# A change to a kernel

A Trainium2 kernel in Tile for eight cores. Each change is traced through the code before it is run; then its result is given, and at the end why.

## The inputs

From the reference program:

~~~python
kernel_name = 'mk_prb_d1_jaxref_r8_17d8d5'
_drawn_inputs = setup_float32
def setup_float32(seed: int=0):
    np.random.seed(seed)
    _w = jnp.asarray
    def _L0_attn_setup():
        import jax, jax.numpy as jnp
        import numpy as np
        D_MODEL = 128
        NUM_HEADS = 16
        D_HEAD = 64
        N_CTX = 256
        BATCH = 4
        NEG_INF = -10000000000.0
        key = jax.random.key(0)
        k1, k2, k3, k4, k5 = jax.random.split(key, 5)
        s = 1.0 / np.sqrt(D_MODEL).astype(np.float32)
        x = jax.random.normal(k1, (BATCH, N_CTX, D_MODEL), dtype=jnp.float32)
        W_K = jax.random.normal(k2, (NUM_HEADS, D_HEAD, D_MODEL), dtype=jnp.float32) * s
        W_Q = jax.random.normal(k3, (NUM_HEADS, D_HEAD, D_MODEL), dtype=jnp.float32) * s
        W_V = jax.random.normal(k4, (NUM_HEADS, D_HEAD, D_MODEL), dtype=jnp.float32) * s
        W_O = jax.random.normal(k5, (D_MODEL, NUM_HEADS * D_HEAD), dtype=jnp.float32) * s
        return {'x': x, 'W_K': W_K, 'W_Q': W_Q, 'W_V': W_V, 'W_O': W_O}
    _L0_attn_in = _L0_attn_setup()
    def _L0_ffn_setup():
        import jax, jax.numpy as jnp
        import numpy as np
        NUM_EXPERTS_TOTAL = 9
        TOP_K = 2
        key = jax.random.key(0)
        k0, k1, k2, k3, k4 = jax.random.split(key, 5)
        B, S, H, I = (2, 256, 128, 352)
        E = NUM_EXPERTS_TOTAL
        x = jax.random.normal(k0, (B, S, H), dtype=jnp.float32)
        Wr = jax.random.normal(k1, (H, E), dtype=jnp.float32) * 0.02
        Wg = jax.random.normal(k2, (E, H, I), dtype=jnp.float32) * 0.02
        Wu = jax.random.normal(k3, (E, H, I), dtype=jnp.float32) * 0.02
        Wd = jax.random.normal(k4, (E, I, H), dtype=jnp.float32) * 0.02
        return {'x': x, 'Wr': Wr, 'Wg': Wg, 'Wu': Wu, 'Wd': Wd}
    _L0_ffn_in = _L0_ffn_setup()
    _d = {'L0_attn_x': _L0_attn_in['x'], 'L0_attn_W_K': _L0_attn_in['W_K'], 'L0_attn_W_Q': _L0_attn_in['W_Q'], 'L0_attn_W_V': _L0_attn_in['W_V'], 'L0_attn_W_O': _L0_attn_in['W_O'], 'L0_ffn_Wr': _L0_ffn_in['Wr'], 'L0_ffn_Wg': _L0_ffn_in['Wg'], 'L0_ffn_Wu': _L0_ffn_in['Wu'], 'L0_ffn_Wd': _L0_ffn_in['Wd']}
    _x0 = _d['L0_attn_x']
    _d['L0_attn_x'] = jax.random.normal(jax.random.fold_in(jax.random.key(0), 1), (2, 1024, 128), dtype=_x0.dtype)
    del _x0
    return _d
def setup_float32(seed=0):
    import zlib
    import numpy as np
    out = dict(_drawn_inputs(seed))
    spreads = {}
    factors = {'L0_ffn_Wr': 8.0, 'L0_ffn_Wg': 8.0, 'L0_ffn_Wu': 8.0, 'L0_ffn_Wd': 8.0}
    for name, (base, spread) in spreads.items():
        noise = np.random.default_rng([zlib.crc32(name.encode()), seed]).standard_normal(out[name].shape)
        drawn = base * np.exp(spread * noise) if base else spread * noise
        out[name] = jnp.asarray(drawn.astype(out[name].dtype))
    for name, factor in factors.items():
        out[name] = (out[name] * factor).astype(out[name].dtype)
    return out
def setup_inputs():
    return {k: jnp.asarray(v).astype(jnp.bfloat16) for k, v in setup_float32(0).items()}
~~~

## The kernel

This version passes the check below.

~~~python
from concourse import bass, mybir
from concourse.libnrt import (
    PhysicalAddress,
    get_dma_mask_from_physical,
    logical_to_physical_core_id,
)
F32 = mybir.dt.float32
BF = mybir.dt.bfloat16
I32 = mybir.dt.int32
U32 = mybir.dt.uint32
AF = mybir.ActivationFunctionType
ALU = mybir.AluOpType
AX = mybir.AxisListType
ET = mybir.EngineType
CORES = 8
GROUP = 4
NE = 9
INTER = 352
N_PRE = 3
LAG = 2
SCORE_BOUND4 = 236.0
def input_shard_spec():
    heads = ("core_b", "hbm")
    return {
        "L0_attn_x": ("core_a", None, None),
        "L0_attn_W_K": (heads, None, None),
        "L0_attn_W_Q": (heads, None, None),
        "L0_attn_W_V": (heads, None, None),
        "L0_attn_W_O": (None, heads),
    }
def _engines(src, dst, want, taken):
    free = get_dma_mask_from_physical(src, dst) & ~taken
    mine = [e for e in range(16) if free >> e & 1][:want]
    assert len(mine) == want
    return sum(1 << e for e in mine)
def _chip(arm):
    rank = arm.logical % CORES
    base = arm.logical - rank
    phys = [
        logical_to_physical_core_id((base + k) % 128, arm.node_id_4, trn_type="TRN2")
        for k in range(CORES)
    ]
    assert phys[rank] == arm.pa.phys
    return rank, phys
def kernel(tc, ins, outs):
    with tc.manual_schedule(engines={ET.PE, ET.Activation, ET.DVE, ET.Pool}):
        _body(tc, ins, outs)
def _body(tc, ins, outs):
    nc = tc.nc
    x, wk, wq, wv, wo = (ins["L0_attn_" + k] for k in ("x", "W_K", "W_Q", "W_V", "W_O"))
    wr, wg, wu, wd = (ins["L0_ffn_" + k] for k in ("Wr", "Wg", "Wu", "Wd"))
    out = outs[0]
    units = [("p", e, None) for e in range(NE)] + [
        ("q", e, e + 1 if e + 1 < NE else None) for e in range(0, NE, 2)
    ]
    cw_d = nc.dram_tensor("cw_d", [NE, 256], BF)
    with (
        tc.sbuf_pool(name="cst", bufs=1) as cst,
        tc.sbuf_pool(name="wrk", bufs=3) as wrk,
        tc.sbuf_pool(name="ptp", bufs=5) as ptp,
        tc.psum_pool(name="ps_s", bufs=2) as ps_s,
        tc.psum_pool(name="ps_z", bufs=2) as ps_z,
        tc.psum_pool(name="ps_m", bufs=2) as ps_m,
        tc.collective(
            replica_groups=[list(range(CORES))],
            shared_outs=[
                (recv := cst.tile([128, GROUP, 256], BF, name="recv"))[:],
                (gath := cst.tile([128, CORES, 256], BF, name="gath"))[:],
            ],
            sems=2,
        ) as cc,
    ):
        xs = cst.tile([128, 8, 128], BF, name="xs")
        xflat = x[0]
        wqs = cst.tile([128, 2, 128], BF, name="wqs")
        wks = cst.tile([128, 2, 128], BF, name="wks")
        wvs = cst.tile([128, 2, 128], BF, name="wvs")
        wos = cst.tile([128, 256], BF, name="wos")
        def load_x(eng, h):
            eng.dma_start(
                out=xs[:, 4 * h : 4 * h + 4, :],
                in_=xflat[512 * h : 512 * h + 512, :].rearrange("(p t) d -> p t d", p=128),
            )
        def load_w(eng, s, w):
            eng.dma_start(out=s[:], in_=w.rearrange("(i j) h d -> (j h) i d", j=2))
        load_x(nc.sync, 0)
        load_w(nc.scalar, wqs, wq)
        load_w(nc.sync, wks, wk)
        load_x(nc.scalar, 1)
        load_w(nc.sync, wvs, wv)
        nc.sync.dma_start(out=wos[:], in_=wo[:, :])
        pid = nc.sync.partition_id()
        xm = cst.tile([128, 2, 128], BF, name="xm")
        nc.sync.dma_start(
            out=xm[:],
            in_=xflat[bass.ds((pid % GROUP) * 256, 256), :].rearrange("(p t) d -> p t d", p=128),
        )
        wrs = cst.tile([128, NE], BF, name="wrs")
        nc.sync.dma_start(out=wrs[:], in_=wr[:, :])
        wgs = cst.tile([128, NE, INTER], BF, name="wgs")
        nc.sync.dma_start(out=wgs[:], in_=wg.rearrange("e d i -> d e i"))
        wus = cst.tile([128, NE, INTER], BF, name="wus")
        nc.sync.dma_start(out=wus[:], in_=wu.rearrange("e d i -> d e i"))
        wds = cst.tile([128, NE, 3, 128], BF, name="wds")
        nc.sync.dma_start(
            out=wds[:, :, 0:2, :], in_=wd[:, 0:256, :].rearrange("e (p c) h -> p e c h", c=2)
        )
        nc.sync.dma_start(
            out=wds[0:96, :, 2, :], in_=wd[:, 256:352, :].rearrange("e p h -> p e h")
        )
        nc.scalar.preload_act_table_set("natural_log_exp_and_others")
        wtile = cst.tile([128, 512], BF, name="wtile")
        nc.vector.memset(wtile[:], 0.0)
        cwp = cst.tile([128, 2, 128], BF, name="cwp")
        nc.vector.memset(cwp[:], 0.0)
        ident = cst.tile([128, 128], BF, name="ident")
        nc.gpsimd.memset(ident[:], 1.0)
        nc.gpsimd.affine_select(
            out=ident[:], in_=ident[:], pattern=[[1, 128]], compare_op=ALU.is_equal,
            fill=0.0, base=0, channel_multiplier=-1,
        )
        eps = cst.tile([128, 1], F32, name="eps")
        nc.gpsimd.memset(eps[:], 1e-5)
        ones_b = cst.tile([128, 128], BF, name="ones_b")
        nc.gpsimd.memset(ones_b[:], 1.0 / 128.0)
        ones_f = cst.tile([128, 1], F32, name="ones_f")
        nc.gpsimd.memset(ones_f[:], 1.0)
        vaug = cst.tile([128, 8, 4, 65], BF, name="vaug")
        nc.gpsimd.memset(vaug[:, :, :, 64:65], 1.0)
        iota9 = cst.tile([128, NE], F32, name="iota9")
        nc.gpsimd.iota(iota9[:], pattern=[[1, NE]], base=0, channel_multiplier=0,
                       allow_small_or_imprecise_dtypes=True)
        def warm(n):
            for _ in range(n):
                wp = ps_z.tile([128, 512], F32, name="z")
                nc.tensor.matmul(wp[:], lhsT=wtile[:, 0:128], rhs=wtile[:], start=True, stop=True)
        wqkT = cst.tile([128, 2, 2, 128], BF, name="wqkT")
        wvoT = cst.tile([128, 2, 2, 128], BF, name="wvoT")
        wvT, woT = wvoT[:, 0], wvoT[:, 1]
        xnT = cst.tile([128, 1024], BF, name="xnT")
        st = cst.tile([128, 10, 6], F32, name="st")
        mv = cst.tile([128, 10, 2], F32, name="mv")
        rstd = cst.tile([128, 10], F32, name="rstd")
        xn = cst.tile([128, 8, 128], BF, name="xn")
        QT = cst.tile([128, 2, 1024], BF, name="QT")
        KT = cst.tile([128, 2, 1024], BF, name="KT")
        def stats(src, k0, k1, base):
            for t in range(k0, k1):
                nc.vector.bn_stats(st[:, t, :], src[:, t - base, :])
        def aggr(k0, k1):
            for t in range(k0, k1):
                nc.vector.bn_aggr(mv[:, t, :], st[:, t, :])
        def inv_std(k0, k1):
            nc.scalar.activation(rstd[:, k0:k1], mv[:, k0:k1, 1], AF.Ln, bias=eps[:])
            nc.scalar.activation(rstd[:, k0:k1], rstd[:, k0:k1], AF.Exp, scale=-0.5)
        def normed(eng, dst, src, k):
            eng.tensor_scalar(
                out=dst, in0=src, scalar1=mv[:, k, 0:1], scalar2=rstd[:, k : k + 1],
                op0=ALU.subtract, op1=ALU.mult,
            )
        def project(h, i, qk, eng):
            cols = slice(512 * h, 512 * h + 512)
            pp = ps_m.tile([128, 512], F32, name="m")
            nc.tensor.matmul(pp[:], lhsT=wqkT[:, qk, i, :], rhs=xnT[:, cols], start=True, stop=True)
            dst = (QT, KT)[qk]
            if eng is nc.scalar:
                eng.copy(dst[:, i, cols], pp[:])
            else:
                eng.tensor_copy(dst[:, i, cols], pp[:])
        def values(kb):
            pp = ps_m.tile([128, 2, 256], F32, name="m")
            for u in range(2):
                nc.tensor.matmul(
                    pp[:, u, :], lhsT=xnT[:, 128 * (kb + u) : 128 * (kb + u) + 128],
                    rhs=wvT.rearrange("p a b -> p (a b)"), start=True, stop=True,
                )
            nc.vector.tensor_copy(
                vaug[:, kb : kb + 2, :, 0:64], pp[:].rearrange("p u (h d) -> p u h d", d=64)
            )
        warm(4)
        pw = ps_m.tile([128, 2, 2, 128], BF, name="m")
        for k, w in enumerate((wqs, wks)):
            for i in range(2):
                nc.tensor.transpose(pw[:, k, i, :], w[:, i, :], ident[:])
        mm = ps_s.tile([128, 2, 512], F32, name="s")
        for i in range(2):
            for j in range(2):
                r = slice(64 * j, 64 * j + 64)
                nc.tensor.matmul(mm[:, j, 128 * i : 128 * i + 128], lhsT=wqs[r, i, :], rhs=wks[r, i, :],
                                 start=True, stop=True)
        stats(xs, 0, 4, 0)
        aggr(0, 4)
        inv_std(0, 4)
        nc.scalar.copy(wqkT[:], pw[:])
        mb = cst.tile([128, 2, 256], BF, name="mb")
        nc.scalar.copy(mb[:], mm[:, :, 0:256])
        stats(xs, 4, 7, 0)
        warm(2)
        normed(nc.gpsimd, xn[:, 3, :], xs[:, 3, :], 3)
        for t in range(3):
            normed(nc.vector, xn[:, t, :], xs[:, t, :], t)
        stats(xs, 7, 8, 0)
        aggr(4, 8)
        pt = ps_m.tile([128, 512], F32, name="m")
        for t in range(4):
            nc.tensor.matmul(pt[:].rearrange("d (p t) -> d t p", t=4)[:, t, :], lhsT=xn[:, t, :], rhs=ident[:],
                             start=True, stop=True)
        nc.scalar.copy(xnT[:, 0:256], pt[:, 0:256])
        nc.vector.tensor_copy(xnT[:, 256:512], pt[:, 256:512])
        gg = ps_s.tile([128, 2, 512], F32, name="s")
        for i in range(2):
            for j in range(2):
                m_h = mb[:, j, 128 * i : 128 * i + 128]
                nc.tensor.matmul(gg[:, j, 128 * i : 128 * i + 128], lhsT=m_h, rhs=m_h, start=True, stop=True)
        inv_std(4, 8)
        for t in range(4, 8):
            normed(nc.gpsimd, xn[:, t, :], xs[:, t, :], t)
        g4 = cst.tile([128, 4], F32, name="g4")
        junk = cst.tile([128, 128], BF, name="junk")
        def square(k):
            i, j = divmod(k, 2)
            nc.scalar.activation(junk[:], gg[:, j, 128 * i : 128 * i + 128], AF.Square,
                                 accum_out=g4[:, k : k + 1])
        square(0)
        project(0, 0, 0, nc.scalar)
        project(0, 0, 1, nc.vector)
        for k in range(1, 4):
            square(k)
        pv = ps_m.tile([128, 2, 2, 128], BF, name="m")
        for i in range(2):
            nc.tensor.transpose(pv[:, 0, i, :], wvs[:, i, :], ident[:])
        for i in range(2):
            nc.tensor.transpose(pv[:, 1, i, :], wos[:, 128 * i : 128 * i + 128], ident[:])
        nc.vector.tensor_copy(wvoT[:], pv[:])
        warm(1)
        zn = cst.tile([128, 8, 256], BF, name="zn")
        zT = cst.tile([128, 2, 1024], BF, name="zT")
        op = cst.tile([128, GROUP, 2, 128], BF, name="op")
        def project_a(c):
            pt = ps_m.tile([128, 2, 256], BF, name="m")
            for u in range(2):
                for i in range(2):
                    nc.tensor.transpose(pt[:, i, 128 * u : 128 * u + 128],
                                        zn[:, 2 * c + u, 128 * i : 128 * i + 128], ident[:])
            nc.vector.tensor_copy(zT[:, :, 256 * c : 256 * c + 256], pt[:])
        def project_b(c):
            po = ps_m.tile([128, 2, 128], F32, name="m")
            for t in range(2):
                for i in range(2):
                    nc.tensor.matmul(
                        po[:, t, :],
                        lhsT=zT[:, i, 256 * c : 256 * c + 256].rearrange("h (p t) -> h t p", t=2)[:, t, :],
                        rhs=woT[:, i, :], start=i == 0, stop=i == 1,
                    )
            nc.vector.tensor_copy(op[:, c, :, :], po[:])
        def scores(qg, hp, kb):
            q0 = max(512 * qg, 128 * kb)
            n = 512 * qg + 512 - q0
            sp = ps_s.tile([128, 2, 512], F32, name="s")
            for j in range(2):
                r = slice(64 * j, 64 * j + 64)
                nc.tensor.matmul(sp[:, j, 0:n], lhsT=KT[r, hp, 128 * kb : 128 * kb + 128],
                                 rhs=QT[r, hp, q0 : q0 + n], start=True, stop=True)
            pt = ptp.tile([128, 2, 512], BF, name="pt")
            nc.scalar.activation(pt[:, :, 0:n], sp[:, :, 0:n], AF.Exp, scale=0.125)
            if 128 * kb >= 512 * qg:
                nc.gpsimd.affine_select(
                    out=pt[:, :, 0:128], in_=pt[:, :, 0:128], pattern=[[0, 2], [1, 128]],
                    compare_op=ALU.is_ge, fill=0.0, base=0, channel_multiplier=-1,
                )
            return pt, q0
        zps = {}
        def weigh(qg, hp, kb, pt, q0):
            if kb == 0:
                zps[qg, hp] = [ps_z.tile([128, 2, 2, 65], F32, name="z") for _ in range(2)]
            zp = zps[qg, hp]
            for qt in range(q0 // 128, 4 * qg + 4):
                w = qt - 4 * qg
                for j in range(2):
                    nc.tensor.matmul(
                        zp[w // 2][:, w % 2, j, :],
                        lhsT=pt[:, j, 128 * qt - q0 : 128 * qt - q0 + 128],
                        rhs=vaug[:, kb, 2 * hp + j, :],
                        start=kb == 0 and w % 2 == 0 and j == 0,
                        stop=kb == qt and w % 2 == 1 and j == 1,
                        skip_group_check=True,
                    )
            if kb >= 4 * qg and kb % 2:
                v = kb % 4 // 2
                rs = wrk.tile([128, 2, 2, 1], F32, name="rs")
                nc.vector.reciprocal(rs[:], zp[v][:, :, :, 64:65])
                qt = 4 * qg + 2 * v
                nc.vector.tensor_tensor(
                    out=zn[:, qt : qt + 2, 128 * hp : 128 * hp + 128].rearrange("p a (j d) -> p a j d", d=64),
                    in0=zp[v][:, :, :, 0:64],
                    in1=rs[:].to_broadcast([128, 2, 2, 64]),
                    op=ALU.mult,
                )
        okf = cst.tile([1, 4], F32, name="okf")
        oki = cst.tile([1, 1], I32, name="oki")
        def bound():
            g1 = ps_m.tile([128, 512], F32, name="m")
            nc.tensor.matmul(g1[0:1, 0:4], lhsT=ones_f[:], rhs=g4[:], start=True, stop=True)
            nc.vector.tensor_scalar(out=okf[:], in0=g1[0:1, 0:4], scalar1=SCORE_BOUND4, scalar2=None, op0=ALU.is_le)
            nc.vector.tensor_reduce(out=oki[:], in_=okf[:], axis=AX.X, op=ALU.min)
        def second_half():
            pt = ps_m.tile([128, 512], F32, name="m")
            for t in range(4):
                nc.tensor.matmul(pt[:].rearrange("d (p t) -> d t p", t=4)[:, t, :], lhsT=xn[:, 4 + t, :], rhs=ident[:],
                             start=True, stop=True)
            nc.vector.tensor_copy(xnT[:, 512:1024], pt[:])
        xmT = cst.tile([128, 2, 128], F32, name="xmT")
        wrc = cst.tile([128, NE], F32, name="wrc")
        lp = {}
        mx = cst.tile([128, 2, 8], F32, name="mx")
        ix = cst.tile([128, 2, 8], U32, name="ix")
        ixf = cst.tile([128, 2, 2], F32, name="ixf")
        dl = cst.tile([128, 2, 1], F32, name="dl")
        w2 = cst.tile([128, 2, 2], F32, name="w2")
        ex = cst.tile([128, 2, 1], F32, name="ex")
        den = cst.tile([128, 2, 1], F32, name="den")
        cw = cst.tile([128, 2, NE], F32, name="cw")
        c2 = cst.tile([128, 2, NE], F32, name="c2")
        xnm = cst.tile([128, 2, 128], BF, name="xnm")
        xmn = cst.tile([128, 256], BF, name="xmn")
        cwT = cst.tile([128, 256], BF, name="cwT")
        cwb = cst.tile([128, NE, 256], BF, name="cwb")
        xe = cst.tile([128, NE, 256], BF, name="xe")
        def route0():
            pt = ps_m.tile([128, 2, 128], BF, name="m")
            for t in range(2):
                nc.tensor.transpose(pt[:, t, :], xm[:, t, :], ident[:])
            nc.vector.tensor_copy(xmT[:], pt[:])
            mu = ps_m.tile([128, NE], F32, name="m")
            nc.tensor.matmul(mu[:], lhsT=ones_b[:], rhs=wrs[:], start=True, stop=True)
            nc.vector.tensor_tensor(out=wrc[:], in0=wrs[:], in1=mu[:], op=ALU.subtract)
        def route1():
            lp[0] = ps_m.tile([128, 2, NE], F32, name="m")
            for t in range(2):
                nc.tensor.matmul(lp[0][:, t, :], lhsT=xmT[:, t, :], rhs=wrc[:], start=True, stop=True)
            for t in range(2):
                nc.vector.max(mx[:, t, :], lp[0][:, t, :])
            for t in range(2):
                nc.vector.max_index(ix[:, t, :], mx[:, t, :], lp[0][:, t, :])
            nc.gpsimd.tensor_sub(dl[:], mx[:, :, 1:2], mx[:, :, 0:1])
            nc.gpsimd.tensor_copy(ixf[:], ix[:, :, 0:2])
        def route_m():
            stats(xm, 8, 10, 8)
            aggr(8, 10)
            inv_std(8, 10)
        def route2():
            for t in range(2):
                nc.scalar.activation(ex[:, t, :], dl[:, t, :], AF.Exp, scale=rstd[:, 8 + t : 9 + t])
            nc.gpsimd.tensor_scalar(out=den[:], in0=ex[:], scalar1=1.0, scalar2=None, op0=ALU.add)
            for t in range(2):
                normed(nc.vector, xnm[:, t, :], xm[:, t, :], 8 + t)
            nc.vector.reciprocal(w2[:, :, 0:1], den[:])
            nc.gpsimd.tensor_mul(w2[:, :, 1:2], ex[:], w2[:, :, 0:1])
            for t in range(2):
                for k, dst in ((0, cw), (1, c2)):
                    nc.gpsimd.tensor_scalar(out=dst[:, t, :], in0=iota9[:], scalar1=ixf[:, t, k : k + 1],
                                            scalar2=w2[:, t, k : k + 1], op0=ALU.is_equal, op1=ALU.mult)
            nc.gpsimd.tensor_add(cwp[:, :, 0:NE], cw[:], c2[:])
        def route3():
            pt = ps_m.tile([128, 2, 128], BF, name="m")
            for t in range(2):
                nc.tensor.transpose(pt[:, t, :], xnm[:, t, :], ident[:])
            nc.vector.tensor_copy(xmn[:], pt[:].rearrange("p a b -> p (a b)"))
        def route4():
            pt = ps_m.tile([128, 2, 128], BF, name="m")
            for t in range(2):
                nc.tensor.transpose(pt[:, t, :], cwp[:, t, :], ident[:])
            nc.vector.tensor_copy(cwT[0:NE, :], pt[0:NE].rearrange("p a b -> p (a b)"))
            nc.sync.dma_start(out=cw_d[:, :], in_=cwT[0:NE, :])
            nc.sync.dma_start(
                out=cwb[:], in_=cw_d[:, :].rearrange("(o e) t -> o e t", o=1).to_broadcast([128, NE, 256])
            )
        def gated(e0, e1):
            nc.gpsimd.tensor_tensor(
                out=xe[:, e0:e1, :], in0=cwb[:, e0:e1, :],
                in1=xmn[:].rearrange("p (o t) -> p o t", o=1).to_broadcast([128, e1 - e0, 256]), op=ALU.mult,
            )
        S, V, DV = nc.scalar, nc.vector, nc.vector
        fill = {
            0: [lambda: values(0), lambda: values(2)],
            1: [lambda: project(0, 1, 0, V), lambda: project(0, 1, 1, V)],
            2: [second_half, bound],
            3: [route_m, route0],
            4: [lambda: project(1, 0, 0, V), route1],
            5: [route2],
            6: [route3],
            7: [],
            8: [route4],
            9: [lambda: project(1, 0, 1, V)],
            10: [lambda: values(4)],
            11: [lambda: values(6)],
            12: [lambda: project_a(0), lambda: project(1, 1, 0, V)],
            13: [lambda: project_b(0)],
            14: [lambda: project(1, 1, 1, V), lambda: project_a(1)],
            15: [lambda: project_b(1)],
            16: [lambda: gated(0, 2)],
            17: [lambda: gated(2, 4)],
            18: [lambda: gated(4, 6)],
            19: [lambda: gated(6, 8)],
            20: [lambda: gated(8, 9)],
        }
        steps = [(qg, hp, kb) for qg in range(2) for hp in range(2) for kb in range(4 * qg + 4)]
        live = []
        for k, s in enumerate(steps):
            live.append(s + scores(*s))
            for f in fill.get(k, []):
                f()
            if len(live) > LAG:
                weigh(*live.pop(0))
        def cols(w, e, c):
            if c == 2:
                return w[:, e, 256:352]
            return w[:, e, 0:256].rearrange("d (p c) -> d c p", c=2)[:, c, :]
        def members(unit):
            kind, a, b = unit
            if kind == "p":
                return 128, [(a, 0), (a, 1)]
            return 96, [(a, 2)] + ([(b, 2)] if b is not None else [])
        def first(dst, unit, w, rhs):
            rows, mem = members(unit)
            for k, (e, c) in enumerate(mem):
                nc.tensor.matmul(dst[0:rows, 256 * k : 256 * k + 256], lhsT=cols(w, e, c), rhs=rhs(e),
                                 start=True, stop=True)
            return rows, 256 * len(mem)
        hid = {}
        def hidden(n_u):
            unit = units[n_u]
            pgu = ps_s.tile([128, 2, 512], F32, name="s")
            rows, n = first(pgu[:, 0, :], unit, wgs, lambda e: xmn[:])
            first(pgu[:, 1, :], unit, wus, lambda e: xe[:, e, :])
            gs = wrk.tile([128, 512], BF, name="gs")
            nc.scalar.activation(gs[0:rows, 0:n], pgu[0:rows, 0, 0:n], AF.Silu)
            hs = cst.tile([128, 512], BF, name="hs%d" % n_u)
            nc.vector.tensor_tensor(out=hs[0:rows, 0:n], in0=gs[0:rows, 0:n], in1=pgu[0:rows, 1, 0:n], op=ALU.mult)
            hid[n_u] = hs
        weigh(*live.pop(0))
        hidden(0)
        project_a(2)
        weigh(*live.pop(0))
        project_b(2)
        hidden(1)
        project_a(3)
        hidden(2)
        project_b(3)
        ok = nc.values_load(oki[0:1, 0:1], min_val=0, max_val=1)
        with tc.If(ok < 1, preferred_fallthrough_block=False):
            causal = cst.tile([128, 128], F32, name="causal")
            nc.gpsimd.memset(causal[:], 3.0e38)
            nc.gpsimd.affine_select(
                out=causal[:], in_=causal[:], pattern=[[-1, 128]], compare_op=ALU.is_ge,
                fill=-3.0e38, base=0, channel_multiplier=1,
            )
            for qt in range(8):
                for hh in range(4):
                    r = slice(64 * (hh % 2), 64 * (hh % 2) + 64)
                    n = 128 * qt + 128
                    sp = ps_s.tile([128, 1024], F32, name="s")
                    for k0 in range(0, n, 512):
                        k1 = min(n, k0 + 512)
                        nc.tensor.matmul(sp[:, k0:k1], lhsT=QT[r, hh // 2, 128 * qt : 128 * qt + 128],
                                         rhs=KT[r, hh // 2, k0:k1], start=True, stop=True)
                    nc.vector.tensor_tensor(out=sp[:, n - 128 : n], in0=sp[:, n - 128 : n], in1=causal[:], op=ALU.min)
                    nc.vector.tensor_scalar(out=sp[:, 0:n], in0=sp[:, 0:n], scalar1=0.125, scalar2=None, op0=ALU.mult)
                    mxr = wrk.tile([128, 1], F32, name="mxr")
                    nc.vector.reduce_max(mxr[:], sp[:, 0:n], axis=AX.X)
                    ngm = wrk.tile([128, 1], F32, name="ngm")
                    nc.vector.tensor_scalar(out=ngm[:], in0=mxr[:], scalar1=-1.0, scalar2=None, op0=ALU.mult)
                    pb = wrk.tile([128, 1024], BF, name="pb")
                    rsum = wrk.tile([128, 1], F32, name="rsum")
                    nc.scalar.activation(pb[:, 0:n], sp[:, 0:n], AF.Exp, bias=ngm[:], accum_out=rsum[:])
                    rin = wrk.tile([128, 1], F32, name="rin")
                    nc.vector.reciprocal(rin[:], rsum[:])
                    pT = wrk.tile([128, 8, 128], BF, name="pT")
                    tp = ps_m.tile([128, 8, 128], BF, name="m")
                    for kb in range(qt + 1):
                        nc.tensor.transpose(tp[:, kb, :], pb[:, 128 * kb : 128 * kb + 128], ident[:])
                    nc.vector.tensor_copy(pT[:, 0 : qt + 1, :], tp[:, 0 : qt + 1, :])
                    zz = ps_z.tile([128, 64], F32, name="z")
                    for kb in range(qt + 1):
                        nc.tensor.matmul(zz[:], lhsT=pT[:, kb, :], rhs=vaug[:, kb, hh, 0:64],
                                         start=kb == 0, stop=kb == qt)
                    nc.vector.tensor_scalar(out=zn[:, qt, 64 * hh : 64 * hh + 64], in0=zz[:], scalar1=rin[:],
                                            scalar2=None, op0=ALU.mult)
                if qt % 2:
                    project_a(qt // 2)
                    project_b(qt // 2)
        for arm in tc.SwitchCoreId([ET.Pool], n=512):
            rank, phys = _chip(arm)
            b = rank // GROUP
            taken, sends = 0, []
            for c in range(GROUP):
                dst = phys[GROUP * b + c]
                m = _engines(phys[rank], dst, 4, taken)
                taken |= m
                pa = PhysicalAddress.from_phys(dst)
                sends.append(bass.RemoteDMATransfer(
                    dma_engine_mask=m, srcs=[op[:, c, :, :].rearrange("p t d -> p (t d)")],
                    dsts=[bass.Dst(recv[:, rank % GROUP, :], rid=arm.pa.rid, pnc=pa.pnc, write_sem=cc.sems[0].sem)],
                ))
            cc.remote_dma_fused(sends)
        cc.wait_inc(cc.sems[0], 16, acquire=[recv[:]])
        acc = [ps_z.tile([128, 128], F32, name="z") for _ in range(2)]
        def down(n_u, stop):
            rows, mem = members(units[n_u])
            hs = hid[n_u]
            for k, (e, c) in enumerate(mem):
                for t in range(2):
                    nc.tensor.matmul(
                        acc[t][:], lhsT=hs[0:rows, 256 * k + 128 * t : 256 * k + 128 * t + 128],
                        rhs=wds[0:rows, e, c, :], start=False, stop=stop and k == len(mem) - 1,
                    )
        for t in range(2):
            nc.tensor.matmul(acc[t][:], lhsT=ident[:], rhs=xm[:, t, :], start=True, stop=False)
        last = len(units) - 1
        for n_u in range(N_PRE, len(units)):
            hidden(n_u)
            if n_u == N_PRE:
                for m in range(N_PRE - 2):
                    down(m, False)
            if n_u == 9:
                for s in range(GROUP):
                    for t in range(2):
                        nc.tensor.matmul(acc[t][:], lhsT=ident[:], rhs=recv[:, s, 128 * t : 128 * t + 128],
                                         start=False, stop=False)
            down(n_u - 2, False)
        down(last - 1, False)
        down(last, True)
        res = cst.tile([128, 256], BF, name="res")
        nc.vector.tensor_copy(res[:, 0:128], acc[0][:])
        nc.scalar.copy(res[:, 128:256], acc[1][:])
        for arm in tc.SwitchCoreId([ET.Pool, ET.SP], n=512):
            rank, phys = _chip(arm)
            masks = [get_dma_mask_from_physical(p, phys[0]) for p in phys]
            pa = PhysicalAddress.from_phys(phys[0])
            cc.remote_dma(gath[:, rank, :], res[:], remote_sem=cc.sems[1], pid=pa.pnc,
                          routing_id=arm.pa.rid, dma_engine_mask=masks[rank])
            if rank == 0:
                cc.wait_inc(cc.sems[1], sum(bin(m).count("1") for m in masks), acquire=[gath[:]])
                nc.sync.dma_start(
                    out=out.rearrange("b (c p t) d -> p (b c) (t d)", c=GROUP, t=2), in_=gath[:]
                )
~~~

## The check

Each version is built for the chip and then run in the instruction-level simulator with its race detector on. The run must end, and the outputs must be finite and agree with the reference within bounds. A version can fail by a data race, a semaphore race, a deadlock, NaN or inf, wrong values, a read of memory that it has not written, or a refusal by the build. The simulator fills memory that was never written with NaN and refuses most reads of bytes that still belong to an earlier tile. Tile gives a tile its slot at its first write; tiles of one tag take their slots in the order in which the code first writes them, while other ready work may be reordered; a deadlock over slots is found when the kernel is built.

## Change 1, to the kernel above

~~~diff
--- before.py
+++ after.py
@@ -16,7 +16,7 @@
 GROUP = 4
 NE = 9
 INTER = 352
-N_PRE = 3
+N_PRE = 2
 LAG = 2
 SCORE_BOUND4 = 236.0
 def input_shard_spec():
@@ -201,18 +201,21 @@
             normed(nc.vector, xn[:, t, :], xs[:, t, :], t)
         stats(xs, 7, 8, 0)
         aggr(4, 8)
-        pt = ps_m.tile([128, 512], F32, name="m")
+        pts = [ps_z.tile([128, 256], F32, name="z") for _ in range(2)]
         for t in range(4):
-            nc.tensor.matmul(pt[:].rearrange("d (p t) -> d t p", t=4)[:, t, :], lhsT=xn[:, t, :], rhs=ident[:],
-                             start=True, stop=True)
-        nc.scalar.copy(xnT[:, 0:256], pt[:, 0:256])
-        nc.vector.tensor_copy(xnT[:, 256:512], pt[:, 256:512])
+            for u in range(2):
+                nc.tensor.matmul(pts[u][:].rearrange("d (p t) -> d t p", t=4)[:, t, :], lhsT=xn[:, t, :],
+                                 rhs=ident[:, 64 * u : 64 * u + 64], start=True, stop=True)
+        nc.scalar.copy(xnT[:, 0:256], pts[0][:])
+        nc.vector.tensor_copy(xnT[:, 256:512], pts[1][:])
+        stats(xm, 8, 10, 8)
+        aggr(8, 10)
         gg = ps_s.tile([128, 2, 512], F32, name="s")
         for i in range(2):
             for j in range(2):
                 m_h = mb[:, j, 128 * i : 128 * i + 128]
                 nc.tensor.matmul(gg[:, j, 128 * i : 128 * i + 128], lhsT=m_h, rhs=m_h, start=True, stop=True)
-        inv_std(4, 8)
+        inv_std(4, 10)
         for t in range(4, 8):
             normed(nc.gpsimd, xn[:, t, :], xs[:, t, :], t)
         g4 = cst.tile([128, 4], F32, name="g4")
@@ -222,8 +225,9 @@
             nc.scalar.activation(junk[:], gg[:, j, 128 * i : 128 * i + 128], AF.Square,
                                  accum_out=g4[:, k : k + 1])
         square(0)
-        project(0, 0, 0, nc.scalar)
-        project(0, 0, 1, nc.vector)
+        warm(1)
+        project(0, 0, 0, nc.vector)
+        project(0, 0, 1, nc.scalar)
         for k in range(1, 4):
             square(k)
         pv = ps_m.tile([128, 2, 2, 128], BF, name="m")
@@ -232,7 +236,6 @@
         for i in range(2):
             nc.tensor.transpose(pv[:, 1, i, :], wos[:, 128 * i : 128 * i + 128], ident[:])
         nc.vector.tensor_copy(wvoT[:], pv[:])
-        warm(1)
         zn = cst.tile([128, 8, 256], BF, name="zn")
         zT = cst.tile([128, 2, 1024], BF, name="zT")
         op = cst.tile([128, GROUP, 2, 128], BF, name="op")
@@ -311,7 +314,7 @@
             nc.vector.tensor_copy(xnT[:, 512:1024], pt[:])
         xmT = cst.tile([128, 2, 128], F32, name="xmT")
         wrc = cst.tile([128, NE], F32, name="wrc")
-        lp = {}
+        lg = cst.tile([128, 2, NE], F32, name="lg")
         mx = cst.tile([128, 2, 8], F32, name="mx")
         ix = cst.tile([128, 2, 8], U32, name="ix")
         ixf = cst.tile([128, 2, 2], F32, name="ixf")
@@ -334,33 +337,31 @@
             mu = ps_m.tile([128, NE], F32, name="m")
             nc.tensor.matmul(mu[:], lhsT=ones_b[:], rhs=wrs[:], start=True, stop=True)
             nc.vector.tensor_tensor(out=wrc[:], in0=wrs[:], in1=mu[:], op=ALU.subtract)
+            for t in range(2):
+                normed(nc.vector, xnm[:, t, :], xm[:, t, :], 8 + t)
         def route1():
-            lp[0] = ps_m.tile([128, 2, NE], F32, name="m")
-            for t in range(2):
-                nc.tensor.matmul(lp[0][:, t, :], lhsT=xmT[:, t, :], rhs=wrc[:], start=True, stop=True)
-            for t in range(2):
-                nc.vector.max(mx[:, t, :], lp[0][:, t, :])
-            for t in range(2):
-                nc.vector.max_index(ix[:, t, :], mx[:, t, :], lp[0][:, t, :])
-            nc.gpsimd.tensor_sub(dl[:], mx[:, :, 1:2], mx[:, :, 0:1])
-            nc.gpsimd.tensor_copy(ixf[:], ix[:, :, 0:2])
-        def route_m():
-            stats(xm, 8, 10, 8)
-            aggr(8, 10)
-            inv_std(8, 10)
+            lp = ps_m.tile([128, 2, NE], F32, name="m")
+            for t in range(2):
+                nc.tensor.matmul(lp[:, t, :], lhsT=xmT[:, t, :], rhs=wrc[:], start=True, stop=True)
+            nc.vector.tensor_copy(lg[:], lp[:])
         def route2():
             for t in range(2):
-                nc.scalar.activation(ex[:, t, :], dl[:, t, :], AF.Exp, scale=rstd[:, 8 + t : 9 + t])
-            nc.gpsimd.tensor_scalar(out=den[:], in0=ex[:], scalar1=1.0, scalar2=None, op0=ALU.add)
-            for t in range(2):
-                normed(nc.vector, xnm[:, t, :], xm[:, t, :], 8 + t)
+                nc.vector.max(mx[:, t, :], lg[:, t, :])
+            for t in range(2):
+                nc.vector.max_index(ix[:, t, :], mx[:, t, :], lg[:, t, :])
+            nc.vector.tensor_sub(dl[:], mx[:, :, 1:2], mx[:, :, 0:1])
+            nc.vector.tensor_copy(ixf[:], ix[:, :, 0:2])
+            nc.vector.tensor_mul(dl[:], dl[:], rstd[:, 8:10].rearrange("p (t o) -> p t o", o=1))
+            nc.scalar.activation(ex[:], dl[:], AF.Exp)
+        def route2b():
+            nc.vector.tensor_scalar(out=den[:], in0=ex[:], scalar1=1.0, scalar2=None, op0=ALU.add)
             nc.vector.reciprocal(w2[:, :, 0:1], den[:])
-            nc.gpsimd.tensor_mul(w2[:, :, 1:2], ex[:], w2[:, :, 0:1])
+            nc.vector.tensor_mul(w2[:, :, 1:2], ex[:], w2[:, :, 0:1])
             for t in range(2):
                 for k, dst in ((0, cw), (1, c2)):
-                    nc.gpsimd.tensor_scalar(out=dst[:, t, :], in0=iota9[:], scalar1=ixf[:, t, k : k + 1],
+                    nc.vector.tensor_scalar(out=dst[:, t, :], in0=iota9[:], scalar1=ixf[:, t, k : k + 1],
                                             scalar2=w2[:, t, k : k + 1], op0=ALU.is_equal, op1=ALU.mult)
-            nc.gpsimd.tensor_add(cwp[:, :, 0:NE], cw[:], c2[:])
+            nc.vector.tensor_add(cwp[:, :, 0:NE], cw[:], c2[:])
         def route3():
             pt = ps_m.tile([128, 2, 128], BF, name="m")
             for t in range(2):
@@ -384,25 +385,25 @@
         fill = {
             0: [lambda: values(0), lambda: values(2)],
             1: [lambda: project(0, 1, 0, V), lambda: project(0, 1, 1, V)],
-            2: [second_half, bound],
-            3: [route_m, route0],
-            4: [lambda: project(1, 0, 0, V), route1],
-            5: [route2],
-            6: [route3],
-            7: [],
-            8: [route4],
-            9: [lambda: project(1, 0, 1, V)],
-            10: [lambda: values(4)],
-            11: [lambda: values(6)],
-            12: [lambda: project_a(0), lambda: project(1, 1, 0, V)],
-            13: [lambda: project_b(0)],
-            14: [lambda: project(1, 1, 1, V), lambda: project_a(1)],
+            2: [second_half],
+            3: [lambda: project(1, 0, 0, V)],
+            4: [bound],
+            5: [route0],
+            6: [route1],
+            7: [route2],
+            8: [route2b],
+            9: [lambda: project(1, 0, 1, V), route4],
+            10: [lambda: values(4), route3],
+            11: [lambda: values(6), lambda: project_a(0)],
+            12: [lambda: project(1, 1, 0, V), lambda: project_b(0)],
+            13: [lambda: project_a(1)],
+            14: [lambda: project(1, 1, 1, V)],
             15: [lambda: project_b(1)],
-            16: [lambda: gated(0, 2)],
-            17: [lambda: gated(2, 4)],
-            18: [lambda: gated(4, 6)],
-            19: [lambda: gated(6, 8)],
-            20: [lambda: gated(8, 9)],
+            17: [lambda: gated(0, 2)],
+            18: [lambda: gated(2, 4)],
+            19: [lambda: gated(4, 6)],
+            20: [lambda: gated(6, 8)],
+            21: [lambda: gated(8, 9)],
         }
         steps = [(qg, hp, kb) for qg in range(2) for hp in range(2) for kb in range(4 * qg + 4)]
         live = []
@@ -435,60 +436,65 @@
             first(pgu[:, 1, :], unit, wus, lambda e: xe[:, e, :])
             gs = wrk.tile([128, 512], BF, name="gs")
             nc.scalar.activation(gs[0:rows, 0:n], pgu[0:rows, 0, 0:n], AF.Silu)
+            hid[n_u] = rows, n, gs, pgu
+        def mult(n_u):
+            rows, n, gs, pgu = hid[n_u]
             hs = cst.tile([128, 512], BF, name="hs%d" % n_u)
             nc.vector.tensor_tensor(out=hs[0:rows, 0:n], in0=gs[0:rows, 0:n], in1=pgu[0:rows, 1, 0:n], op=ALU.mult)
             hid[n_u] = hs
         weigh(*live.pop(0))
-        hidden(0)
         project_a(2)
         weigh(*live.pop(0))
+        hidden(0)
         project_b(2)
+        project_a(3)
         hidden(1)
-        project_a(3)
-        hidden(2)
+        mult(0)
         project_b(3)
+        mult(1)
         ok = nc.values_load(oki[0:1, 0:1], min_val=0, max_val=1)
-        with tc.If(ok < 1, preferred_fallthrough_block=False):
-            causal = cst.tile([128, 128], F32, name="causal")
+        with tc.If(ok < 1):
+            causal = cst.tile([128, 1920], F32, name="causal")
             nc.gpsimd.memset(causal[:], 3.0e38)
             nc.gpsimd.affine_select(
-                out=causal[:], in_=causal[:], pattern=[[-1, 128]], compare_op=ALU.is_ge,
-                fill=-3.0e38, base=0, channel_multiplier=1,
+                out=causal[:], in_=causal[:], pattern=[[-1, 1920]], compare_op=ALU.is_ge,
+                fill=-3.0e38, base=896, channel_multiplier=1,
             )
-            for qt in range(8):
+            with tc.For_i(0, 8, 1) as qt:
+                qc = cst.tile([128, 2, 128], BF, name="qc")
+                nc.vector.tensor_copy(qc[:], QT[:, :, bass.ds(qt * 128, 128)])
                 for hh in range(4):
                     r = slice(64 * (hh % 2), 64 * (hh % 2) + 64)
-                    n = 128 * qt + 128
                     sp = ps_s.tile([128, 1024], F32, name="s")
-                    for k0 in range(0, n, 512):
-                        k1 = min(n, k0 + 512)
-                        nc.tensor.matmul(sp[:, k0:k1], lhsT=QT[r, hh // 2, 128 * qt : 128 * qt + 128],
-                                         rhs=KT[r, hh // 2, k0:k1], start=True, stop=True)
-                    nc.vector.tensor_tensor(out=sp[:, n - 128 : n], in0=sp[:, n - 128 : n], in1=causal[:], op=ALU.min)
-                    nc.vector.tensor_scalar(out=sp[:, 0:n], in0=sp[:, 0:n], scalar1=0.125, scalar2=None, op0=ALU.mult)
-                    mxr = wrk.tile([128, 1], F32, name="mxr")
-                    nc.vector.reduce_max(mxr[:], sp[:, 0:n], axis=AX.X)
-                    ngm = wrk.tile([128, 1], F32, name="ngm")
-                    nc.vector.tensor_scalar(out=ngm[:], in0=mxr[:], scalar1=-1.0, scalar2=None, op0=ALU.mult)
-                    pb = wrk.tile([128, 1024], BF, name="pb")
-                    rsum = wrk.tile([128, 1], F32, name="rsum")
-                    nc.scalar.activation(pb[:, 0:n], sp[:, 0:n], AF.Exp, bias=ngm[:], accum_out=rsum[:])
-                    rin = wrk.tile([128, 1], F32, name="rin")
+                    for k0 in range(0, 1024, 512):
+                        nc.tensor.matmul(sp[:, k0 : k0 + 512], lhsT=qc[r, hh // 2, :],
+                                         rhs=KT[r, hh // 2, k0 : k0 + 512], start=True, stop=True)
+                    sc = cst.tile([128, 1024], F32, name="sc")
+                    nc.vector.tensor_tensor(out=sc[:], in0=sp[:], in1=causal[:, bass.ds(qt * (-128) + 896, 1024)], op=ALU.min)
+                    mxr = cst.tile([128, 1], F32, name="mxr")
+                    nc.vector.reduce_max(mxr[:], sc[:], axis=AX.X)
+                    nc.vector.tensor_scalar(out=sc[:], in0=sc[:], scalar1=mxr[:], scalar2=-3.0e38,
+                                            op0=ALU.subtract, op1=ALU.max)
+                    pb = cst.tile([128, 1024], BF, name="pb")
+                    rsum = cst.tile([128, 1], F32, name="rsum")
+                    nc.scalar.activation(pb[:], sc[:], AF.Exp, scale=0.125, accum_out=rsum[:])
+                    rin = cst.tile([128, 1], F32, name="rin")
                     nc.vector.reciprocal(rin[:], rsum[:])
-                    pT = wrk.tile([128, 8, 128], BF, name="pT")
+                    pT = cst.tile([128, 8, 128], BF, name="pT")
                     tp = ps_m.tile([128, 8, 128], BF, name="m")
-                    for kb in range(qt + 1):
+                    for kb in range(8):
                         nc.tensor.transpose(tp[:, kb, :], pb[:, 128 * kb : 128 * kb + 128], ident[:])
-                    nc.vector.tensor_copy(pT[:, 0 : qt + 1, :], tp[:, 0 : qt + 1, :])
+                    nc.vector.tensor_copy(pT[:], tp[:])
                     zz = ps_z.tile([128, 64], F32, name="z")
-                    for kb in range(qt + 1):
+                    for kb in range(8):
                         nc.tensor.matmul(zz[:], lhsT=pT[:, kb, :], rhs=vaug[:, kb, hh, 0:64],
-                                         start=kb == 0, stop=kb == qt)
-                    nc.vector.tensor_scalar(out=zn[:, qt, 64 * hh : 64 * hh + 64], in0=zz[:], scalar1=rin[:],
+                                         start=kb == 0, stop=kb == 7)
+                    nc.vector.tensor_scalar(out=zn[:, bass.ds(qt, 1), 64 * hh : 64 * hh + 64],
+                                            in0=zz[:].rearrange("p (o d) -> p o d", o=1), scalar1=rin[:],
                                             scalar2=None, op0=ALU.mult)
-                if qt % 2:
-                    project_a(qt // 2)
-                    project_b(qt // 2)
+            for c in range(GROUP):
+                project_a(c)
+                project_b(c)
         for arm in tc.SwitchCoreId([ET.Pool], n=512):
             rank, phys = _chip(arm)
             b = rank // GROUP
@@ -519,9 +525,7 @@
         last = len(units) - 1
         for n_u in range(N_PRE, len(units)):
             hidden(n_u)
-            if n_u == N_PRE:
-                for m in range(N_PRE - 2):
-                    down(m, False)
+            mult(n_u)
             if n_u == 9:
                 for s in range(GROUP):
                     for t in range(2):
~~~

### Trace

1. Diff in order.
 - `N_PRE` goes 3→2.
 - The first-half transpose moves from one "m" tile to two "z" tiles `pts`.
 - `stats`/`aggr` for `xm` come early; `inv_std(4, 10)`.
 - `warm(1)` moves up; the `project(0,0,*)` engines swap.
 - `lp` dict becomes a local PSUM tile plus SBUF `lg` [128,2,9] F32.
 - `route_m` is gone; its work is spread; `xnm` moves to `route0`; `route2`/`route2b` run on DVE, except the `AF.Exp` on ACT.
 - `fill` is reordered.
 - `hidden` is split into `hidden` and `mult`; the tail is reordered.
 - The fallback uses `For_i`, a 1920-wide `causal`, and `qc`, `sc`, `pb`, `pT` in `cst`.
 - The catch-up `down` loop is removed.

2. `pts[u]` is [128,256] F32, 1 KiB, one bank. The view "d (p t) -> d t p" with t=4 gives 64 columns per t; rhs `ident[:, 64*u : 64*u+64]` is also 64 wide. Column 4p+t of `pts[1]` gets token p'=64+p, t, which is sequence position 256+4p+t. That is `xnT[:, 256:512]`. Each matmul has start=True in a bank where others already wrote: the Trainium skill's PSUM page says such a start clears bits, not data, and nothing accumulates afterwards. All 256 columns are written (t=0..3).

3. Could the "z" slots lock? The warm tiles before have no reader. `pts[0]` then `pts[1]` are first written in list order (t=0, u=0 then u=1). The next z is the moved `warm(1)`: it needs `pts[0]` or `pts[1]` released, the former by `nc.scalar.copy(xnT[:, 0:256], ...)`, the latter by DVE's copy. ACT reaches that after `mb`, which needs `mm` from PE, issued earlier. No back edge.

4. ACT then runs `inv_std(4, 10)`, which reads `mv[:, 4:10, 1]`. Entries 4..7 come from `aggr(4, 8)`, 8 and 9 from `aggr(8, 10)`, both earlier in the code. DVE reaches the latter after copying `pts[1]`, waiting on PE only, and on the `xm` DMA, which waits for no compute. `st` and `mv` hold 10 entries. PE's `gg` needs `mb`, ahead of `inv_std` on ACT. No cycle.

5. "m" slots: `pw` (freed by ACT `wqkT`), project Q (DVE copy), project K (ACT copy), `pv` (DVE). ACT order is square(0), K copy, squares 1..3; `pv` needs the Q slot freed by DVE or the K slot freed by ACT. K's tile waits for no later item. Closed.

6. Routing. `route0` (fill 5) writes `xmT`, `wrc`, `xnm`; rstd 8,9 are present. `route1` (6) writes `lg` whole from two matmuls into `lp`. `route2` (7): max over 9 elements, indices, `dl`, `ixf` (U32 to F32 copy), then `dl` times `rstd[:, 8:10]` viewed [128,2,1], matching `dl`. exp(dl*rstd) is the former value. `route2b` (8) reads `ex` and writes `den`, `w2`, `cw`, `c2`, `cwp`. Both pointer scalars are F32 [128,1], and operands are SBUF. `route4` (9) transposes `cwp`, `route3` (10) gives `xmn`. `gated` at 17..21 needs both. In-place and same-engine reads get semaphores from the scheduler's tracking of accesses.

7. Attention schedule: 24 steps; fills at k precede weigh(k-2). Step 4 needs project(0,1,*) from fill 1. Step 8 needs Q of half 2, hp 0: fill 3, after `second_half` at fill 2. Step 12 needs K: fill 9. Step 16 needs project(1,1,0): fill 12. Step 20 needs project(1,1,1): fill 14. weigh(12) at k=14 needs `values(4)`: fill 10; weigh(14) at 16 needs `values(6)`: fill 11.

8. Does the earlier `project_a(0)` at 11 read unwritten `zn`? It reads qt 0,1. The hp 1 part is normalised in weigh(5), at k=7. `project_a(1)` at 13 needs weigh(7), at k=9. `project_b(0)` at 12 and `project_b(1)` at 15 follow their `zT`. All written.

9. Tail: weigh(22) precedes `project_a(2)`, which needs kb=5 of hp 1, step 21, weighed at k=23. weigh(23) precedes `project_a(3)`. `hidden(0)` and `hidden(1)` each take one "s" slot; `mult(0)` and `mult(1)` release both before the branch and before any third "s" tile. `gs` has three buffers. In the final loop `mult(n_u)` follows `hidden(n_u)` directly.

10. `down` coverage: 14 units. n_u=2 does `down(0)`, n_u=3 `down(1)`, n_u=13 `down(11)`, then 12 and 13. Each once, `hs` existing under `hid[n_u] = hs`. The ident/xm matmul with start=True stays first in each `acc`; recv joins at n_u=9. The removed loop would be `range(0)` anyway.

11. Fallback, built even if untaken. `causal` keeps 3e38 where 896+p-f≥0. With the slice start 896-128qt, column k is kept where k ≤ 128qt+p: right. qt=0 covers 896..1920, exactly the tile's end; qt=7 covers 0..1024; both in range. Masked scores: -3e38 minus the max, clamped at -3.0e38, times 0.125, exp gives 0; no inf. `sp` is 4 KiB, two banks, one matmul per bank. `tp` is 8*128*2 = 2 KiB, one bank. `zz` accumulates 8 blocks with one start; masked probabilities are zero and all `vaug` blocks are written. `zn[:, bass.ds(qt,1), ...]` is [128,1,64], as is the `zz` view.

12. Single-buffer tiles in the loop: `sc` for hh=1 is written by DVE after ACT's exp of hh=0; DVE has already waited for that through `rsum`, `tp` and `zz`. `pb` is rewritten by ACT once PE transposed it. `qc` is rewritten after the back edge. No cycle. `project_a`/`project_b` run after the loop, with `zn` complete.

13. Does the builder accept a negative multiplier, `qt * (-128) + 896`, and a loop within `tc.If` under a manual schedule? The deciding builder lines are not shown. With qt in 0..7 the offsets are non-negative. Nothing printed refuses it; some risk remains.

14. Space: the new fallback tiles add 7168+4096+512+2048+2048 bytes, and `wrk` drops 12288 for `pb` and `pT`, so growth is under 4 KiB. The large `cst` tiles sum to roughly 110 KiB against about 208. PSUM stays 4+2+2 = 8 banks.

15. Weighing: no missing writer, slot cycle or wrong value was found. The riskiest new access is the dynamic `causal` slice, closed by width 1920 with base 896 and qt from 0 to 7. Next is `pgu` held across two `hidden` calls, closed by `mult(0)` and `mult(1)` before the branch. The forecast is a pass, with leftover doubt on how the builder treats the dynamic loop.

Verdict before the run: it passes the check (chance of passing: 82 in 100).

### Result

The version passed the check.

## Why change 1 passed

A near version deadlocked:

~~~text
concourse.bass_interp.DeadlockException: Deadlock detected!
Tile s_784 (needed by I-764, BassTileConditionalBlock from kernel.py::455) is waiting for a slot of tag 's' (without tag= or offset=, a tile's tag is its name) of pool 'ps_s' (bufs=2); only 1 of that tag's slots is held (by s_735), but this control-flow block can't start until as many are free as its body uses.
If the tiles on a line above must be live at the same time, raise bufs= for their tag or give some of them another tag.
Core 0, ins I-968, BassTileSwitchBlock from kernel.py::497 deadlocked waiting for instruction I-967, InstTensorCopy from kernel.py::258 to complete in instruction I-968
[cut]
~~~

From that version to this one:

~~~diff
--- before.py
+++ after.py
@@ -452,4 +452,5 @@
         mult(0)
         project_b(3)
+        mult(1)
         ok = nc.values_load(oki[0:1, 0:1], min_val=0, max_val=1)
         with tc.If(ok < 1):
@@ -524,6 +525,4 @@
         last = len(units) - 1
         for n_u in range(N_PRE, len(units)):
-            if n_u == N_PRE:
-                mult(n_u - 1)
             hidden(n_u)
             mult(n_u)
~~~

The riskiest place is the split of `hidden`. Its `pgu` tile has tag "s" in `ps_s` (`bufs=2`), and the only reader of its second half is now the multiply in `mult`. The `tc.If(ok < 1)` body also takes "s" tiles (`sp = ps_s.tile([128, 1024], F32, name="s")`). The message gives the rule: a control-flow block cannot start until as many slots are free as its body uses. In this version `mult(0)` and then `mult(1)` stand before `values_load`, so both `pgu` tiles have their last reader before the block.

The near version did `mult(n_u - 1)` with `n_u == N_PRE`, that is `mult(1)`, after the `If`. Its message says that `s_784`, needed by the conditional block, waits while `s_735` holds one of the two slots. `s_735` is likely the `pgu` of `hidden(1)`. With one slot free the block still waits, so its body needs both. The release lay behind the block, hence the cycle. The wait of `I-968` on `I-967` is likely downstream.

In the kernel before the change `hidden` ended with its own multiply, so no "s" tile stayed live across the branch. The build found the near version's deadlock, so no program reached a chip.

The trace in hindsight. Step 9 decided it: both `mult` calls release the "s" slots "before the branch". It did not state that the block needs every slot its body uses free at its start; only the near message shows that rule. Step 14's "roughly 110 KiB" for the large `cst` tiles is off: the `cst` tiles of 512 bytes or more per partition add up to 104,640 bytes, about 102 KiB. Its growth holds: 15,872 added less 12,288 is 3,584 bytes. The pass settles step 13's doubt, which rested on builder lines that are not printed: the build accepts `qt * (-128) + 896` and the `For_i` inside `tc.If`. Whether the fallback body ran is not shown. Step 15 ranked the `causal` slice first and the held `pgu` second; the near run shows the latter was the real danger.

To carry over. Under a manual schedule, when a PSUM tile's last reader is split off into a later call, check that every such reader comes before any `tc.If` whose body uses the same tag, unless the tag has slots to spare for both. The block needs as many free slots as the tiles first written in its body use before it can start, even if its branch may never be taken.
